# A change to a kernel

A Trainium2 kernel in raw Bass. Each change is traced through the code before it is run; then its result is given, and at the end why.

## The inputs

From the reference program:

~~~python
kernel_name = 'mk_recurrent_d2_jaxref_r8_34a7ce'
~~~

The reference program's inputs, by name, type and shape:

~~~text
L0_attn_x: float32 [4, 1024, 128]
L0_attn_k1: float32 [16, 128]
L0_attn_k2: float32 [16, 128]
L0_attn_k3: float32 [16, 128]
L0_attn_a1: float32 [16, 64, 1]
L0_attn_a2: float32 [16, 64, 1]
L0_attn_b1: float32 [16, 64, 1]
L0_attn_b2: float32 [16, 64, 1]
L0_attn_c: float32 [16, 64, 1]
L0_attn_value_weight: float32 [16, 128, 64]
L0_attn_output_weight: float32 [16, 128, 64]
L0_ffn_norm_w: float32 [128]
L0_ffn_w_macro: float32 [4, 128]
L0_ffn_w_micro: float32 [4, 2, 128]
L0_ffn_w1: float32 [8, 256, 128]
L0_ffn_w2: float32 [8, 128, 256]
L1_attn_rby: float32 [3]
L1_attn_Wq: float32 [128, 128]
L1_attn_bq: float32 [128]
L1_attn_Wk: float32 [128, 128]
L1_attn_bk: float32 [128]
L1_attn_Wv: float32 [128, 128]
L1_attn_bv: float32 [128]
L1_attn_Wo: float32 [128, 128]
L1_attn_bo: float32 [128]
L1_attn_ln_gamma: float32 [128]
L1_attn_ln_beta: float32 [128]
L1_ffn_wqkv: float32 [2, 128, 1536]
L1_ffn_q_scale: float32 [2, 64]
L1_ffn_k_scale: float32 [2, 64]
L1_ffn_wo: float32 [2, 512, 128]
L1_ffn_ln_g: float32 [2, 128]
L1_ffn_ln_b: float32 [2, 128]
L1_ffn_w1: float32 [2, 128, 682]
L1_ffn_b1: float32 [2, 682]
L1_ffn_w2: float32 [2, 341, 128]
L1_ffn_b2: float32 [2, 128]
~~~

## The kernel

This version passes the check below. Parts that the changes do not touch are left out, as marked.

~~~python
from contextlib import ExitStack
import numpy as np
import concourse.bass as bass
from concourse import mybir
from concourse.alu_op_type import AluOpType as ALU
ACT = mybir.ActivationFunctionType
F32 = mybir.dt.float32
BF16 = mybir.dt.bfloat16
I32 = mybir.dt.int32
AX = mybir.AxisListType.X
B, N, W = 4, 1024, 128
P = 128
T = N // P
HALF = 512
H0, A0 = 16, 64
NPOS = 64
HA = H0 * A0
CH = HA // P
E, F = 8, 256
NG, EPG = 4, 2
LOOPS = 2
# ... lines 22 to 27 stand in the diff
STACK = DK * 6
PIECES_M = 2
HALVES = 2 * NGRP
UNITS = HALVES * T
MPH = 32
AHEAD = MPH + 12
HL, DL, WIN = 8, 64, 64
# ... lines 35 to 45 left out
def build(nc, d, out):
    with ExitStack() as ctx:
        def sb(name, shape, dt=F32):
            return ctx.enter_context(nc.sbuf_tensor(name, shape, dt))
        def sem(name):
            return ctx.enter_context(nc.semaphore(name))
        PS = ctx.enter_context(nc.psum_tensor("PS", [P, 8, HALF], F32))
        def pair(i):
            return PS[:, i:i + 2, :].rearrange("p a n -> p (a n)")
# ... lines 55 to 64 stand in the diff
        rot_c = sb("rot_c", [P, DEPTH, T, 2, DL])
        rot_s = sb("rot_s", [P, DEPTH, T, 2, DL])
        sc = sb("sc", [P, 16])
        cq, ofac, epsr = sc[:, 0:1], sc[:, 1:2], sc[:, 2:3]
        bqc = sc[:, 4:5]
        gam = sb("gam", [P, W])
        x_in = sb("x_in", [P, T, W])
        xf = sb("xf", [P, T, W])
        s_at = sb("s_at", [P, T, W])
        zz = sb("zz", [P, T, W])
        x1 = sb("x1", [P, T, W])
        xn2 = sb("xn2", [P, T, W])
        tmp = sb("tmp", [P, T, W])
        tmp2 = sb("tmp2", [P, T, W])
        xa, s1 = s_at, zz
        xn = xn2
        xT = sb("xT", [P, N])
        st6 = sb("st6", [P, T, 6])
        mv = sb("mv", [P, T, 2])
        var = sb("var", [P, T])
        nr_y = sb("nr_y", [P, T])
        nr_t = sb("nr_t", [P, T])
        nmr = sb("nmr", [P, T])
        arena = sb("arena", [P, 22528])
        used = [0]
        def take(shape, dt=F32, at=None):
            n = int(np.prod(shape))
            words = n if dt == F32 else (n + 1) // 2
            if at is None:
                at = used[0]
                used[0] += words
            assert at + words <= 22528, (shape, at, words)
            v = arena[:, at:at + words]
            if dt == BF16:
                v = v.bitcast(BF16)
            names = " ".join(f"d{i}" for i in range(len(shape)))
            return v.rearrange(f"p ({names}) -> p {names}", **{f"d{i}": s for i, s in enumerate(shape)})
        nrow = take([N])
        u_a = take([2, N])
        u_k = take([2, N])
        sinb = take([2, N])
# ... lines 106 to 108 left out
        p2s = take([T, H0])
        band_f = take([2, KEYS])
        one_f = take([2, N], BF16)
        used[0] = 0
        cl = take([T, 48])
        ex = take([T, 48])
# ... lines 115 to 127 stand in the diff
        ym = take([4, T // 2, W])
        used[0] = l0_end
        lr = take([T, 12])
        re = take([T, 12])
# ... lines 132 to 143 left out
        xr0, xr0T = xf, x1[:].rearrange("p t w -> p (t w)")
        used[0] = 0
        QS = take([NGRP, 2, N], BF16)
        KS = take([NGRP, 2, N], BF16)
        vaug = take([T, H1, 32])
        pb_at = used[0]
        pb = take([8, N])
        at = pb_at
        qkf = take([2, N], F32, at); at += 2 * N
        qkr = take([2, N], F32, at); at += 2 * N
        qk3 = take([2, 3, N], BF16, at)
        on = tmp[:].rearrange("p t w -> p (t w)")
        den_t = tmp2[:].rearrange("p t w -> p (t w)")
        o_t = xT[:]
# ... lines 158 to 161 left out
        kT = take([4, WIN + N])
        qT = take([4, N])
# ... lines 164 to 171 left out
        after = used[0]
# ... lines 173 to 176 left out
        hT = take([N], F32, after + 4 * 2 * INNER)
        flat = [v[:].rearrange("p t w -> p (t w)") for v in (tmp, x_in, s_at, tmp2)]
        qk_a = part[0:2] + flat[0:2]
        qk_b = flat[2:4]
        qk_sq = part[2:4]
# ... lines 182 to 188 stand in the diff
        sh_ps hsh hcp_v hT_ps hT hT_late qkv_ps sq rotb rqe qkr kq_ps kq vl s_lps ml p_exp pn ssq ssq_ok rq0 rot vz ptd pt_ps pt o_lps olT ol_ps xf
        ffn_tile g_ps a_ps gl hg y2_ps xb gfin obuf
        cleared dve_step act_step arrive""".split()
        l0_names = names[1:names.index("xn2")]
        S = {n: sem(n) for n in names}
# ... lines 194 to 197 left out
            def link(ins):
                n[0] += 1
                ins.then_inc(s, 1)
                eng.wait_ge(s, n[0])
            return link
        up_ring = []
        for k in range(2 * LOOPS):
            for e in range(E):
                if k in (1, 2) and e == 3:
                    up_ring.append(("xT", k + 1, 0))
                if k in (1, 2) and e == 4:
                    up_ring.append(("rt", k + 1, 0))
# ... lines 210 to 225 left out
        def bc(v, shape, axis):
            return v.unsqueeze(axis).broadcast_to(shape)
# ... lines 228 to 232 left out
        def _(sp):
# ... lines 234 to 243 left out
            sp.sem_inc(S["out_gone"], 1)
            with sp.Fori(0, B) as b:
# ... lines 246 to 252 left out
                def load_group(g):
                    for r in range(2):
# ... lines 255 to 265 left out
                        sp.dma_start(KS[64 * r + STACK:64 * r + STACK + PIECES_M, g],
                                     d["scr_1"].rearrange("i (s n) -> i s n", n=N)).then_inc(S["qs_loaded%d" % g], 16)
                def load_max(h):
# ... lines 269 to 275 left out
                    rows = scr_m[h % 2].rearrange("i (s r n) -> r i s n", r=2, n=HALF)
                    for r in range(2):
                        sp.dma_start(QS[64 * r + STACK:64 * r + STACK + PIECES_M, g, :, HALF * hq:HALF * hq + HALF],
# ... lines 279 to 321 left out
                sp.sem_inc(go, 1)
                sp.wait_ge(out_done, b * 16 + 16)
                sp.sem_inc(S["out_gone"], 1)
            sp.wait_ge(x_loaded, 16 * (B + 1))
# ... lines 326 to 335 stand in the diff
                    half = slice(T // 2 * (k % 2), T // 2 * (k % 2) + T // 2)
                    for e in range(E - 1):
                        m = E * k + e
                        pool.wait_ge(S["ym"], m + 1)
# ... lines 340 to 344 left out
                pool.tensor_tensor(xa[:], xa[:], bc(res["bo"][:], [P, T, W], 1), ALU.add).then_inc(S["xab"], 1)
# ... lines 346 to 350 left out
                for l in range(DEPTH):
                    for t in range(T + 2):
# ... lines 353 to 357 left out
                        if t >= 2:
# ... lines 359 to 362 left out
                            pool.tensor_tensor(v, v, bc(rq[:, t - 2, HL:], [P, HL, DL], 2), ALU.mult)\
                                .then_inc(S["qkr"], 1)
                    if l == 0:
                        pool.wait_ge(S["x2"], T)
                        pool.tensor_tensor(s1[:], s1[:], bc(gam[:], [P, T, W], 1), ALU.mult).then_inc(S["s1"], 1)
                        pool.wait_ge(S["s1"], 1)
                        pool.tensor_tensor(s1[:], s1[:], bc(res["ln_beta"][:], [P, T, W], 1), ALU.add)\
# ... lines 370 to 372 left out
                    pool.tensor_tensor(tmp2[:], xf[:], bc(res["b2f"][:, l], [P, T, W], 1), ALU.add)\
# ... lines 374 to 376 left out
        def _(act):
            act.wait_ge(S0["dve0"], 1)
            for i in range(2):
                for c in range(CH):
                    n = i * CH + c
# ... lines 382 to 385 left out
            act.wait_ge(S0["u_ready"], 2 * CH + 1)
# ... lines 387 to 393 left out
            with act.Fori(0, B) as b:
                link = stepper(act, S["act_step"])
                for i in range(2):
                    act.wait_ge(S["xnT_ps"], 4 * i + 4)
# ... lines 398 to 424 stand in the diff
                            hf = (k + 1) % 2
                            act.wait_ge(S["xrT_ps"], 8 + 4 * k)
                            act.activation(xT[:, HALF * hf:HALF * hf + HALF], PS[:, up_bank("xT", k + 1, 0), :],
                                           ACT.Identity, scale=res["norm_w"][:, 0:1]).then_inc(S["xrT"], 1)
# ... lines 429 to 434 left out
                        if k in (1, 2) and e == 5:
                            half = slice(T // 2 * ((k + 1) % 2), T // 2 * ((k + 1) % 2) + T // 2)
# ... lines 437 to 443 left out
                for i in range(2):
                    act.wait_ge(S["xaT_ps"], 4 * i + 4)
                    act.copy(xT[:, i * HALF:i * HALF + HALF], PS[:, i, :]).then_inc(S["xaT"], 1)
                for qk in range(2):
                    act.wait_ge(S["q_ps" if qk == 0 else "k_ps"], 1)
                    if qk == 0:
                        act.activation(qkf[:, 0], pair(2), ACT.Identity, bias=bqc, scale=cq).then_inc(S["qkf"], 1)
                    else:
                        act.activation(qkf[:, 1], pair(4), ACT.Identity, bias=res["bk"][:, 0:1]).then_inc(S["qkf"], 1)
                for qk in range(2):
                    act.wait_ge(S["qkf"], qk + 1)
                    act.copy(qk3[:, qk, 0], qkf[:, qk]).then_inc(S["bf1"], 1)
                for qk in range(2):
                    act.wait_ge(S["r1"], qk + 1)
                    act.copy(qk3[:, qk, 1], qkr[:, qk]).then_inc(S["bf2"], 1)
                act.wait_ge(S["scr_w"], 16 * PARTS_W)
                for n in range(2 * UNITS + 3):
                    if n < 2 * UNITS:
# ... lines 462 to 464 left out
                        act.activation(pb[:, n % 8], pair(2 * (n % 2)), ACT.Exp).then_inc(S["p"], 1)
                    if n >= 16 and n % 16 == 2:
# ... lines 467 to 471 left out
                        act.copy(on[:, HALF * hq:HALF * hq + HALF], PS[:, 4, :]).then_inc(S["on"], 1)
                for l in range(DEPTH):
                    for i in range(2):
                        act.wait_ge(S["hT_ps"], 16 * l + 4 * i + 4)
                        act.copy(hT[0:64, i * HALF:i * HALF + HALF], PS[0:64, 1 + i, :]).then_inc(S["hT"], 1)
                    if l == 0:
                        act.wait_ge(S["cleared"], 3)
                    for t in range(T + 4):
# ... lines 480 to 488 left out
                        if t < T:
# ... lines 490 to 492 left out
                            act.activation(qk_sq[u % 2], pair(2 * (t % 2)), ACT.Square).then_inc(S["sq"], 1)
                            act.copy(vl[:, t], PS[:, 4 + t % 2, :]).then_inc(S["vl"], 1)
# ... lines 495 to 498 left out
                    for u in range(T + 4):
# ... lines 500 to 510 left out
                        if 2 <= u <= T + 1:
# ... lines 512 to 515 left out
                            act.copy(pt[:, m % 2, 0], PS[:, 4, :].rearrange("p (c n) -> p c n", c=4)).then_inc(S["pt"], 1)
                        if 3 <= u <= T + 2:
# ... lines 518 to 521 left out
                            act.copy(olT[:, q % 2], PS[:, 6, :].rearrange("p (c n) -> p c n", c=4))\
                                .then_inc(S["olT"], 1)
                    for i in range(2):
                        act.wait_ge(S["hT_ps"], 16 * l + 8 + 4 * i + 4)
                        act.activation(xT[:, i * HALF:i * HALF + HALF], PS[:, 1 + i, :], ACT.Identity,
# ... lines 527 to 539 left out
        def _(dve):
# ... lines 541 to 546 left out
            k0 = [1]
            def link(ins):
                k0[0] += 1
                ins.then_inc(S0["dve0"], 1)
# ... lines 551 to 556 stand in the diff
                for c in range(CH):
                    n = i * CH + c
                    if n >= 2:
                        dve.wait_ge(S0["sn"], n - 1)
                    a, o = pa[:, 2 * i, c:c + 1], pa[:, 2 * i + 1, c:c + 1]
                    link(dve.tensor_scalar(u_a[:, n % 2], nrow, a, o, ALU.mult, ALU.add))
                    link(dve.tensor_scalar(u_k[:, n % 2], u_a[:, n % 2], MAGIC, MAGIC, ALU.add, ALU.subtract))
                    dve.tensor_tensor(u_a[:, n % 2], u_a[:, n % 2], u_k[:, n % 2], ALU.subtract)\
# ... lines 565 to 569 left out
            link(dve.tensor_tensor(ang, bc(res["pos"][:], [P, T, W // 2], 2), bc(res["pe_base"][:], [P, T, W // 2], 1),
                                   ALU.mult))
            link(dve.tensor_scalar(ang_k, ang, 1.0 / TWO_PI, MAGIC, ALU.mult, ALU.add))
            link(dve.tensor_scalar(ang_k, ang_k, MAGIC, None, ALU.subtract))
# ... lines 574 to 592 left out
            for l in range(DEPTH):
                for qk in range(2):
                    if qk == 0:
                        link(dve.tensor_scalar(res["qk_scale"][:, l, 0], res["qk_scale"][:, l, 0], 8.0, None, ALU.mult))
                    link(dve.tensor_tensor(rot_c[:, l, :, qk], rot_src[:, :, 2 * qk],
                                           bc(res["qk_scale"][:, l, qk, 0], [P, T, DL], 1), ALU.mult))
                    link(dve.tensor_tensor(rot_s[:, l, :, qk], rot_src[:, :, 2 * qk + 1],
                                           bc(res["qk_scale"][:, l, qk, 1], [P, T, DL], 1), ALU.mult))
            dve.wait_ge(S0["p_ps"], 2 * CH)
            link(dve.tensor_copy(p1.rearrange("p t h -> p (t h)"), PS[:, 0, 0:T * H0]))
            dve.tensor_scalar(p2s.rearrange("p t h -> p (t h)"), PS[:, 1, 0:T * H0], 20.0, -20.0, ALU.min, ALU.max)\
# ... lines 604 to 624 left out
            def norm_apply(src, dst, done, ts=range(T)):
                for t in ts:
                    dve.tensor_scalar(dst[:, t], src[:, t], nr_y[:, t:t + 1], nmr[:, t:t + 1],
                                      ALU.mult, ALU.add).then_inc(done, 1)
# ... lines 629 to 634 left out
            with dve.Fori(0, B) as b:
# ... lines 636 to 647 left out
                def route_in(r, a, m_ps):
                    mac, mic = lr[:, a, 0:NG], lr[:, a, NG:12].rearrange("p t (g e) -> p t g e", e=EPG)
                    emac, emic = re[:, a, 0:NG], re[:, a, NG:12].rearrange("p t (g e) -> p t g e", e=EPG)
                    nt = a.stop - a.start
                    dve.wait_ge(S["rt"], r + 1)
                    dve.tensor_copy(lr[:, a].rearrange("p t c -> p (t c)"), m_ps).then_inc(S["rt_read"], 1)
                    dve.wait_ge(S["rt_read"], r + 1)
                    link(dve.tensor_reduce(rsm[:, a, 0], mac, AX, ALU.max))
                    link(dve.tensor_reduce(rsm[:, a, 1:5], mic, AX, ALU.max))
                    link(dve.tensor_tensor(emac, mac, bc(rsm[:, a, 0], [P, nt, NG], 2), ALU.subtract))
                    dve.tensor_tensor(emic, mic, bc(rsm[:, a, 1:5], [P, nt, NG, EPG], 3), ALU.subtract)\
                        .then_inc(S["rt_in"], 1)
                def route_out(r, a):
                    nt = a.stop - a.start
                    emac, emic = re[:, a, 0:NG], re[:, a, NG:12].rearrange("p t (g e) -> p t g e", e=EPG)
                    pmac, pmic = rp[:, a, 0:NG], rp[:, a, NG:12].rearrange("p t (g e) -> p t g e", e=EPG)
                    c1, c2, rk, sl_, sw_, um_, ue_ = cmp1[:, a], cmp2[:, a], rank[:, a], selw[:, a], sw[:, a], um[:, a], ue[:, a]
                    dve.wait_ge(S["rt_ex"], r + 1)
                    link(dve.tensor_reduce(rsm[:, a, 0], emac, AX, ALU.add))
                    link(dve.tensor_reduce(rsm[:, a, 1:5], emic, AX, ALU.add))
                    link(dve.reciprocal(rinv[:, a], rsm[:, a]))
                    link(dve.tensor_tensor(pmac, emac, bc(rinv[:, a, 0], [P, nt, NG], 2), ALU.mult))
                    link(dve.tensor_tensor(pmic, emic, bc(rinv[:, a, 1:5], [P, nt, NG, EPG], 3), ALU.mult))
                    sq4 = [P, nt, NG, NG]
                    link(dve.tensor_tensor(c1, bc(pmac, sq4, 2), bc(pmac, sq4, 3), ALU.is_gt))
                    link(dve.tensor_tensor(c2, bc(pmac, sq4, 2), bc(pmac, sq4, 3), ALU.is_equal))
                    link(dve.tensor_tensor(c2, c2, bc(res["before"][:], sq4, 1), ALU.mult))
                    link(dve.tensor_tensor(c1, c1, c2, ALU.add))
                    link(dve.tensor_reduce(rk, c1, AX, ALU.add))
                    link(dve.tensor_scalar(rk, rk, 2.0, None, ALU.is_lt))
                    link(dve.tensor_tensor(sl_, pmac, rk, ALU.mult))
                    link(dve.tensor_reduce(sw_, sl_, AX, ALU.add))
                    link(dve.tensor_scalar(sw_, sw_, 1e-9, None, ALU.add))
                    link(dve.reciprocal(sw_, sw_))
                    link(dve.tensor_tensor(sl_, sl_, bc(sw_, [P, nt, NG], 2), ALU.mult))
                    link(dve.tensor_reduce(um_, pmic, AX, ALU.max))
                    link(dve.tensor_scalar(ue_, um_, 1e-9, None, ALU.add))
                    link(dve.reciprocal(ue_, ue_))
                    link(dve.tensor_tensor(um_, um_, ue_, ALU.mult))
                    link(dve.tensor_tensor(sl_, sl_, um_, ALU.mult))
                    link(dve.tensor_tensor(first[:, a], pmic[:, :, :, 0], pmic[:, :, :, 1], ALU.is_ge))
                    link(dve.tensor_tensor(comb[:, a, :, 0], sl_, first[:, a], ALU.mult))
                    link(dve.tensor_tensor(comb[:, a, :, 1], sl_, comb[:, a, :, 0], ALU.subtract))
                dve.wait_ge(xn_tiles, b * T + T)
                rms_scales(xn, xr0, range(T))
                rms_apply(xn, xr0, range(T))
                dve.wait_ge(S["lg"], 1)
                lg = PS[:, 4, 0:T * 48].rearrange("p (t c) -> p t c", c=48)
                link(dve.tensor_tensor(cl[:, :, 0:16], lg[:, :, 0:16], p1[:], ALU.add))
# ... lines 697 to 704 stand in the diff
                    if t < T - 2:
                        link(ins)
                ins.then_inc(S["rs"], 1)
                link(dve.tensor_tensor(alpha, p2e[:], extra, ALU.mult))
                dve.wait_ge(S["den_ps"], 1)
# ... lines 710 to 740 stand in the diff
                    dve.wait_ge(S["ym"], m + 1)
                    dve.wait_ge(S["z"], m)
                    dve.tensor_tensor(zz[:, half], zz[:, half], ym[:, m % 4], ALU.add).then_inc(S["z"], 1)
                def gate(hf):
                    half = slice(T // 2 * hf, T // 2 * hf + T // 2)
                    dve.wait_ge(S["g0"], hf + 1)
                    link(dve.tensor_tensor(tmp[:, half], tmp[:, half], s_at[:, half], ALU.mult))
                    link(dve.tensor_tensor(x1[:, half], x_in[:, half], tmp[:, half], ALU.add))
                    ts = range(T // 2 * hf, T // 2 * hf + T // 2)
                    norm_scales(x1, 1e-5, ts)
                    norm_apply(x1, xn2, S["xn2"], ts)
                for k in range(2 * LOOPS):
                    for e in range(E):
                        m = E * k + e
                        half = slice(T // 2 * (k % 2), T // 2 * (k % 2) + T // 2)
# ... lines 756 to 760 left out
                        dve.tensor_tensor(ym[:, m % 4], PS[:, 4 + m % 4, :].rearrange("p (t w) -> p t w", w=W),
                                          bc(comb[:, half, e // EPG, e % EPG], [P, T // 2, W], 2), ALU.mult)\
# ... lines 763 to 765 left out
                        if k in (1, 2):
                            nh = (k + 1) % 2
                            ts = range(T // 2 * nh, T // 2 * nh + T // 2)
                            nx = slice(ts[0], ts[-1] + 1)
                            if e == 0:
                                dve.wait_ge(S["z"], E * k)
                                dve.wait_ge(S["out_gone"], 1)
                                rms_scales(zz, tmp2, ts)
                                rms_apply(zz, tmp2, ts)
                            if e == 4:
                                route_in(k, nx, PS[:, up_bank("rt", k + 1, 0), 0:T // 2 * 12])
                            if e == 5:
                                route_out(k, nx)
# ... lines 779 to 784 left out
                for qk in range(2):
                    dve.wait_ge(S["bf1"], qk + 1)
                    dve.tensor_tensor(qkr[:, qk], qkf[:, qk], qk3[:, qk, 0], ALU.subtract).then_inc(S["r1"], 1)
# ... lines 788 to 794 left out
                for qk in range(2):
                    dve.wait_ge(S["bf2"], qk + 1)
                    dve.tensor_tensor(qk3[:, qk, 2], qkr[:, qk], qk3[:, qk, 1], ALU.subtract).then_inc(S["bf3"], 1)
# ... lines 798 to 806 left out
                for h in range(HALVES):
                    for n in range(MPH):
                        t, hf, j = n // 8, n // 2 % 2, n // 4 % 2 * 2 + n % 2
# ... lines 810 to 839 left out
                for l in range(DEPTH):
# ... lines 841 to 843 left out
                    def rotate(t):
# ... lines 845 to 851 left out
                        shape = [P, 2, HL, DL]
# ... lines 853 to 890 left out
                    for u in range(T + 6):
                        n = T * l + u
                        if 2 <= u <= T + 1:
# ... lines 894 to 897 left out
                            dve.tensor_tensor(v, v, bc(rl[:, m % 3], [P, 2, 4, KEYS], 3), ALU.mult).then_inc(S["pn"], 1)
# ... lines 899 to 955 left out
        def _(pe):
            def mm(o, w, v, start=True, stop=True, **kw):
                return pe.matmul(o, w, v, start=start, stop=stop, **kw)
            pe.wait_ge(S0["w_loaded"], 16 * len(RESIDENT))
            for i in range(2):
                for c in range(CH):
                    n = i * CH + c
                    pe.wait_ge(S0["sn"], n + 1)
                    for t in range(T):
                        ins = mm(PS[:, i, H0 * t:H0 * t + H0], sinb[:, n % 2, P * t:P * t + P], res["c_blk"][:, c],
                                 start=(c == 0 and t == 0), stop=(c == CH - 1), skip_group_check=True)
                    ins.then_inc(S0["p_ps"], 1)
            pe.wait_ge(S0["p_read2"], 1)
            def transposes(src, bank, ready, done, base=0):
                for t in range(T):
                    if ready:
                        pe.wait_ge(S[ready], base + t + 1)
                    pe.transpose(PS[:, bank + t // 4, P * (t % 4):P * (t % 4) + P], src[:, t], ident[:])\
                        .then_inc(S[done], 1)
            with pe.Fori(0, B) as b:
                pe.wait_ge(xn_tiles, b * T + T)
                transposes(xn, 6, None, "xnT_ps")
                pe.wait_ge(S["xnT"], 2)
                for t in range(T):
# ... lines 980 to 1039 stand in the diff
                        if kind == "up":
                            pe.wait_ge(S["hs"], FC * k + c + 1)
                        elif kind == "xT":
                            pe.wait_ge(S["xrT"], k + 1)
                        else:
                            pe.wait_ge(S["rt_read"], k)
                def up(k, c):
                    hf = k % 2
                    up_free(up_at["up", k, c])
                    src = xr0T if k < 2 else xT
                    mm(PS[:, up_bank("up", k, c), :], res["w1e"][:, P * c:P * c + P],
                       src[:, HALF * hf:HALF * hf + HALF]).then_inc(S["up_ps"], 1)
                def down(k, e):
# ... lines 1053 to 1057 left out
                        pe.wait_ge(S["s"], T)
                    for t in range(T // 2):
                        for i in range(2):
                            c = 2 * e + i
# ... lines 1062 to 1068 stand in the diff
                    for e in range(E):
                        if k in (1, 2) and e == 3:
                            up_free(up_at["xT", k + 1, 0])
                            hf = (k + 1) % 2
                            for t in range(T // 2):
                                pe.wait_ge(S["xr"], 4 + 4 * k + t + 1)
                                pe.transpose(PS[:, up_bank("xT", k + 1, 0), P * t:P * t + P],
                                             tmp2[:, T // 2 * hf + t], ident[:]).then_inc(S["xrT_ps"], 1)
                        if k in (1, 2) and e == 4:
                            up_free(up_at["rt", k + 1, 0])
                            hf = (k + 1) % 2
                            pe.wait_ge(S["xrT"], k + 2)
                            for t in range(T // 2):
                                ins = mm(PS[:, up_bank("rt", k + 1, 0), 12 * t:12 * t + 12],
                                         xT[:, HALF * hf + P * t:HALF * hf + P * t + P], res["w_route"][:])
                            ins.then_inc(S["rt"], 1)
# ... lines 1085 to 1090 left out
                for i in range(2):
                    ins = mm(PS[:, 2 + i, :], res["wq"][:], xT[:, HALF * i:HALF * i + HALF])
                ins.then_inc(S["q_ps"], 1)
                for i in range(2):
                    ins = mm(PS[:, 4 + i, :], res["wk"][:], xT[:, HALF * i:HALF * i + HALF])
                ins.then_inc(S["k_ps"], 1)
                for t in range(T):
                    ins = mm(PS[:, 6 + t // 4, W * (t % 4):W * (t % 4) + W], xT[:, P * t:P * t + P], res["wv"][:])
# ... lines 1099 to 1108 left out
                def maxima(lo, hi):
                    for m in range(lo, min(hi, MPH * HALVES), 2):
                        h, n = m // MPH, m % MPH
                        g, hq = h // 2, h % 2
                        t, hf, s = n // 8, n // 2 % 2, n // 4 % 2
# ... lines 1114 to 1117 left out
                        q0 = HALF * hq + P * t
# ... lines 1119 to 1130 left out
                for n in range(2 * UNITS + 3):
# ... lines 1132 to 1145 left out
                    if n >= 3:
# ... lines 1147 to 1152 left out
                        for j in range(GH):
                            c = HALF * (j % 2) + HALF // 2 * i
                            ins = mm(PS[32 * j:32 * j + 32, 4, HALF // 2 * i:HALF // 2 * i + HALF // 2],
                                     vaug[:, k, GH * (h // 2) + j], pb[:, (2 * u + j // 2) % 8, c:c + HALF // 2],
                                     start=(k == 0 and i == 0), stop=(k == T - 1), tile_position=(0, 32 * j),
                                     skip_group_check=True)
# ... lines 1159 to 1166 left out
                for l in range(DEPTH):
# ... lines 1168 to 1195 left out
                    def scores(t):
# ... lines 1197 to 1199 left out
                        for r in range(2):
                            for b2 in range(2):
                                first = 0 if t == 0 and b2 == 0 else 1
                                mm(PS[64 * b2:64 * b2 + 64, 2 * (n % 2) + r, :].rearrange("p (c k) -> p c k", k=KEYS),
                                   identb[64 * r:64 * r + 64, 64 * r:64 * r + 64],
                                   bc(band[64 * r:64 * r + 64, first], [64, 4, KEYS], 1), stop=False,
                                   tile_position=(64 * r, 64 * b2))
# ... lines 1207 to 1226 left out
                    for u in range(T + 4):
# ... lines 1228 to 1230 left out
                        if 3 <= u <= T + 2:
# ... lines 1232 to 1239 left out
                            for c in range(4):
                                for b2 in range(2):
                                    for r in range(2):
                                        h = 2 * c + r
                                        ins = mm(PS[64 * r:64 * r + 64, 6, P * c + 64 * b2:P * c + 64 * b2 + 64],
                                                 (vl if b2 else vz)[:, t, DL * h:DL * h + DL],
                                                 pt[:, m % 2, r, c, 64 * b2:64 * b2 + 64], tile_position=(0, 64 * r))
                            ins.then_inc(S["o_lps"], 1)
                        if 2 <= u <= T + 1:
                            m = n - 2
                            pe.wait_ge(S["pn"], m + 1)
                            for r in range(2):
                                if m:
                                    pe.wait_ge(S["ptd" if r else "pt"], m)
                                for c in range(4):
                                    ins = pe.transpose(PS[:, 4 + r, P * c:P * c + P], pl[:, m % 3, r, c], ident[:])
                                ins.then_inc(S["pt_ps"], 1)
                        if 4 <= u <= T + 3:
# ... lines 1258 to 1261 left out
                            for c in range(4):
                                ins = mm(PS[:, 7, 0:W], olT[:, q % 2, c], res["wol"][:, l, c],
# ... lines 1264 to 1266 left out
                    mm(PS[:, 7, W:W + 64], shift[:], xf[:, T - 1, 64:W], stop=False)
                    mm(PS[:, 7, W:W + 64], shift_in[:], xf[:, T - 2, 64:W], start=False).then_inc(S["sh_ps"], 1)
                    transposes(s_at, 1, "ffn_tile", "hT_ps", base=T * l)
                    pe.wait_ge(S["hT"], 4 * l + 4)
                    def second(k):
                        pe.wait_ge(S["hg"], 3 * l + k + 1)
                        c, m = HC[k]
                        for t in range(T):
                            ins = mm(PS[:, 7 if t < 4 else 0, W * (t % 4):W * (t % 4) + W], hg[0:m, k, P * t:P * t + P],
                                     res["wf2"][0:m, l, k], start=(k == 0 and t % 4 == 0), stop=(k == 2),
                                     skip_group_check=True)
                            if k == 2 and t % 4 == 3:
                                ins.then_inc(S["y2_ps"], 1)
                    for i, (c, m) in enumerate(HC):
                        n = l * 3 + i
                        for part, bank, done, read in ((HID, 3, "g_ps", "gl"), (0, 5, "a_ps", "hg")):
                            if n:
                                pe.wait_ge(S[read], n)
                            for k in range(2):
                                ins = mm(PS[0:m, bank + k, :], res["wf1"][:, l, part + c:part + c + m],
                                         xT[:, HALF * k:HALF * k + HALF])
                            ins.then_inc(S[done], 1)
                        if i:
                            second(i - 1)
# ... lines 1291 to 1297 stand in the diff
    ("norm_w", (1,), F32), ("w_route", (12,), F32), ("w1e", (E * F,), F32), ("w2e", (FC, W), F32),
    ("rby", (3,), F32), ("wq", (W,), F32), ("wk", (W,), F32), ("wv", (W,), F32), ("wo1", (W,), F32),
    ("bq", (1,), F32), ("bk", (1,), F32), ("bv", (W,), F32), ("bo", (W,), F32),
    ("ln_gamma", (W,), F32), ("ln_beta", (W,), F32),
    ("wqkv", (DEPTH, 3 * INNER), F32), ("qk_scale", (DEPTH, 2, 2, DL), F32), ("wol", (DEPTH, 4, W), F32),
    ("ln_g", (DEPTH,), F32), ("ln_b", (DEPTH,), F32), ("wf1", (DEPTH, 2 * HID), F32), ("wf2", (DEPTH, 3, W), F32),
    ("b1a", (DEPTH * 3,), F32), ("b1g", (DEPTH * 3,), F32), ("b2f", (DEPTH, W), F32),
]
def constants():
    c = {}
# ... lines 1308 to 1315 stand in the diff
    c["shift_in"] = np.zeros((P, P), f)
    c["shift_in"][P - 1, 0] = 1
    q, k = np.arange(P)[:, None] % WIN, np.arange(KEYS)[None, :]
    seen = (k >= q) & (k <= q + WIN)
# ... lines 1320 to 1322 left out
    c["before"] = np.broadcast_to((g[None, :] < g[:, None]).astype(f), (P, NG, NG)).copy()
    c["pos"] = (np.arange(T)[None, :] * P + np.arange(P)[:, None]).astype(f)
    i_even = np.arange(0, W, 2).astype(f)
    c["pe_base"] = np.broadcast_to(np.power(f(10000.0), f(2.0) * i_even / f(W)).astype(f), (P, W // 2)).copy()
    c["nrow"] = np.broadcast_to(np.linspace(0.0, 1.0, N, dtype=f), (P, N)).copy()
    half = np.arange(0, DL, 2).astype(f)
    inv = (f(1.0) / np.power(f(10000.0), half / f(DL))).astype(f)
    t = np.arange(N).astype(f)
    fr = (t[:, None] * inv[None, :]).astype(np.float64)
    fr = np.concatenate([fr, fr], -1)
    base = ((half + f(0.4 * DL)) / f(1.4 * DL)).astype(np.float64)
    power = ((t - N // 2) / f(WIN // 2)).astype(np.float64)
    s = base[None, :] ** power[:, None]
    s = np.concatenate([s, s], -1)
    sign = np.concatenate([-np.ones(DL // 2), np.ones(DL // 2)])
# ... lines 1338 to 1340 left out
def layouts(i):
    f = np.float32
    def rows(v):
        return np.broadcast_to(np.asarray(v)[None], (P,) + np.asarray(v).shape).copy()
    def chunks(v, n):
        return np.ascontiguousarray(v.reshape((n, P) + v.shape[1:]).swapaxes(0, 1))
# ... lines 1347 to 1350 left out
    r["vw"] = a["L0_attn_value_weight"].transpose(1, 0, 2).reshape(W, HA)
    r["wo0"] = chunks(a["L0_attn_output_weight"].transpose(0, 2, 1).reshape(HA, W), CH)
    r["pos_ab"] = np.stack([a[f"L0_attn_{n}"].reshape(CH, P).T for n in ("a1", "b1", "a2", "b2")], 1)
    cb = np.zeros((P, CH, H0), f)
    cc = a["L0_attn_c"].reshape(H0, NPOS)
    for h in range(H0):
# ... lines 1357 to 1359 left out
    r["w_route"] = np.concatenate([a["L0_ffn_w_macro"], a["L0_ffn_w_micro"].reshape(E, W)], 0).T
# ... lines 1361 to 1400 left out
~~~

## The check

Each version is built for the chip and then run in the instruction-level simulator with its race detector on. The run must end, and the outputs must be finite and agree with the reference within bounds. A version can fail by a data race, a semaphore race, a deadlock, NaN or inf, wrong values, a read of memory that it has not written, or a refusal by the build. The simulator fills memory that was never written with NaN and refuses most reads of bytes that still belong to an earlier tile.

## Change 1, to the kernel above

~~~diff
--- before.py
+++ after.py
@@ -22,6 +22,7 @@
 FC = E * F // P
 H1, DK = 16, 8
 GH, NGRP = 4, 4
+PCS = 3
 PARTS_W = 6
 Q_STACK = (0, 0, 0, 1, 1, 2)
 K_STACK = ((0, 3), (3, 2), (5, 1))
@@ -55,10 +56,11 @@
         res = {}
         for name, shape, dt in RESIDENT:
             res[name] = sb(name, [P] + list(shape), dt)
-        ident, upper, last_row, ones = res["ident"], res["upper"], res["last_row"], res["ones"]
+        ident, upper, ones = res["ident"], res["upper"], res["ones"]
         shift, shift_in = res["shift"], res["shift_in"]
         identb = sb("identb", [P, P], BF16)
         band = sb("band", [P, 2, KEYS], BF16)
+        pick = sb("pickb", [P, H0], BF16)
         p1 = sb("p1", [P, T, H0])
         p2e = sb("p2e", [P, T, H0])
         pe_tok = sb("pe_tok", [P, T, W])
@@ -115,13 +117,19 @@
         rsum = take([T, H0])
         alpha = take([T, H0])
         den0 = take([T, H0])
-        Aw = take([T, H0])
-        Bw = take([T, H0])
-        cv = take([2, HA])
-        csb = take([2, HA])
-        ub = take([2, HA])
-        o_all = take([T, HA])
-        oT = take([2, CH, P])
+        rem = take([T, H0])
+        AB = take([2, T, H0])
+        rem2 = take([2, T, H0])
+        cross3 = take([T, PCS, H0], BF16)
+        AB3 = take([T, 2, 64], BF16)
+        cross3T = take([N], BF16)
+        AB3T = take([N], BF16)
+        vsb = take([2, N])
+        cv = take([2, N])
+        sm = take([2, N])
+        bsb = take([2, N])
+        ub = take([2, N])
+        oT = take([2, N])
         l0_end = used[0]
         used[0] = 0
         hs = take([8, HALF])
@@ -182,7 +190,7 @@
         used[0] = 4 * (WIN + N)
         gl = take([2, N])
         hg = take([3, N])
-        names = """out_gone xnT_ps xnT lg clipped ex rs den_ps ab v_ps cv u cum_ps csb t1 o oT_ps oT s_ps s
+        names = """out_gone xnT_ps xnT lg clipped ex c3 c3T_ps c3T rs den_ps ab ab3 ab3T_ps ab3T v_ps vsb x_ps cv sm bx_ps bsb ax_ps t1 ub o s_ps s
         xr xrT_ps xrT rt rt_read rt_in rt_ex up_ps hs y ym z g0 xn2
         xa xaT_ps xaT q_ps k_ps v1_ps qkf bf1 r1 bf2 bf3 vaug scr_w qs_loaded0 qs_loaded1 qs_loaded2 qs_loaded3 mx_ps mx mneg mT_ps msp m_scr m_row
         st_ps p pv on on_moved otn xab op_ps x2 s1
@@ -326,10 +334,18 @@
         @block.gpsimd
         def _(pool):
             with pool.Fori(0, B) as b:
-                for t in range(T):
-                    pool.wait_ge(S["t1"], t + 1)
-                    pool.wait_ge(S["u"], t + 1)
-                    pool.tensor_tensor(o_all[:, t], o_all[:, t], ub[:, t % 2], ALU.add).then_inc(S["o"], 1)
+                for c in range(CH + 1):
+                    if c >= 1:
+                        k = c - 1
+                        pool.wait_ge(S["t1"], k + 1)
+                        pool.wait_ge(S["ub"], k + 1)
+                        pool.tensor_tensor(oT[:, k % 2], oT[:, k % 2], ub[:, k % 2], ALU.add).then_inc(S["o"], 1)
+                    if c < CH:
+                        pool.wait_ge(S["vsb"], c + 1)
+                        pool.wait_ge(S["bsb"], c + 1)
+                        if c >= 2:
+                            pool.wait_ge(S["o"], c - 1)
+                        pool.tensor_tensor(ub[:, c % 2], vsb[:, c % 2], bsb[:, c % 2], ALU.mult).then_inc(S["ub"], 1)
                 pool.wait_ge(S["s"], T)
                 pool.memset(vaug[:, :, :, DK:32], 1.0).then_inc(S["cleared"], 1)
                 for k in range(2 * LOOPS):
@@ -398,27 +414,35 @@
                     act.copy(xT[:, i * HALF:i * HALF + HALF], PS[:, 6 + i, :]).then_inc(S["xnT"], 1)
                 act.wait_ge(S["clipped"], 1)
                 act.activation(ex, cl, ACT.Exp).then_inc(S["ex"], 1)
+                def move_v(c):
+                    act.wait_ge(S["v_ps"], c + 1)
+                    if c >= 2:
+                        act.wait_ge(S["cv"], c - 1)
+                        act.wait_ge(S["ub"], c - 1)
+                    act.copy(vsb[:, c % 2], pair(0)).then_inc(S["vsb"], 1)
                 for i in range(2):
                     act.wait_ge(S["xrT_ps"], 4 * i + 4)
                     act.activation(xr0T[:, i * HALF:i * HALF + HALF], PS[:, 6 + i, :], ACT.Identity,
                                    scale=res["norm_w"][:, 0:1]).then_inc(S["xrT"], 1)
-                for t in range(T):
-                    act.wait_ge(S["cum_ps"], t + 1)
-                    if t >= 2:
-                        act.wait_ge(S["t1"], t - 1)
-                    act.copy(csb[:, t % 2], pair(4 + 2 * (t % 2))).then_inc(S["csb"], 1)
-                    if t == 1:
+                act.wait_ge(S["c3T_ps"], 1)
+                act.copy(cross3T[0:PCS * H0], PS[0:PCS * H0, 2:4, :].rearrange("p a n -> p (a n)")).then_inc(S["c3T"], 1)
+                move_v(0)
+                act.wait_ge(S["ab3T_ps"], 1)
+                act.copy(AB3T, pair(4)).then_inc(S["ab3T"], 1)
+                move_v(1)
+                for c in range(CH):
+                    act.wait_ge(S["bx_ps"], c + 1)
+                    if c >= 2:
+                        act.wait_ge(S["ub"], c - 1)
+                    act.copy(bsb[:, c % 2], pair(4)).then_inc(S["bsb"], 1)
+                    if c + 2 < CH:
+                        move_v(c + 2)
+                    if c == 1:
                         act.wait_ge(S["rt_in"], 1)
                         act.activation(re, re, ACT.Exp).then_inc(S["rt_ex"], 1)
-                for t in range(T):
-                    act.wait_ge(S["oT_ps"], t + 1)
-                    if t >= 2:
-                        act.wait_ge(S["s_ps"], t - 1)
-                    act.copy(oT[:, t % 2].rearrange("p c n -> p (c n)"), pair(2 * (t % 2))).then_inc(S["oT"], 1)
-                    if t % 4 == 3:
-                        act.wait_ge(S["s_ps"], t + 1)
-                        act.copy(s_at[:, t - 3:t + 1].rearrange("p t w -> p (t w)"), PS[:, 4 + t // 4, :])\
-                            .then_inc(S["s"], 4)
+                act.wait_ge(S["s_ps"], CH)
+                for i in range(2):
+                    act.copy(s_at[:, 4 * i:4 * i + 4].rearrange("p t w -> p (t w)"), PS[:, 6 + i, :]).then_inc(S["s"], 4)
                 for k in range(2 * LOOPS):
                     for e in range(E):
                         if k in (1, 2) and e == 3:
@@ -551,6 +575,7 @@
                 dve.wait_ge(S0["dve0"], k0[0])
             link(dve.tensor_copy(identb[:], ident[:]))
             link(dve.tensor_copy(band[:], band_f))
+            link(dve.tensor_copy(pick[:], res["pick"][:]))
             pa = res["pos_ab"]
             link(dve.tensor_scalar(pa[:], pa[:], 1.0 / TWO_PI, None, ALU.mult))
             for i in range(2):
@@ -697,8 +722,13 @@
                 link(dve.tensor_scalar(cl[:, :, 16:48], lg[:, :, 16:48], 20.0, -20.0, ALU.min, ALU.max))
                 dve.tensor_scalar(cl[:, :, 0:16], cl[:, :, 0:16], 20.0, -20.0, ALU.min, ALU.max)\
                     .then_inc(S["clipped"], 1)
+                dve.memset(AB3[:, :, :, PCS * H0:], 0.0)
                 dve.wait_ge(S["ex"], 1)
                 cross, diag, extra = ex[:, :, 0:16], ex[:, :, 16:32], ex[:, :, 32:48]
+                link(dve.tensor_copy(cross3[:, :, 0], cross))
+                link(dve.tensor_tensor(rem, cross, cross3[:, :, 0], ALU.subtract))
+                link(dve.tensor_copy(cross3[:, :, 1], rem))
+                dve.tensor_tensor(cross3[:, :, 2], rem, cross3[:, :, 1], ALU.subtract).then_inc(S["c3"], 1)
                 link(dve.memset(rsum[:, 0], 0.0))
                 for t in range(T - 1):
                     ins = dve.tensor_tensor(rsum[:, t + 1], rsum[:, t], cross[:, t], ALU.add)
@@ -710,31 +740,29 @@
                 link(dve.tensor_tensor(den0, PS[:, 5, 0:T * H0].rearrange("p (t h) -> p t h", h=H0), alpha, ALU.mult))
                 link(dve.tensor_tensor(den0, den0, diag, ALU.add))
                 link(dve.reciprocal(den0, den0))
-                link(dve.tensor_tensor(Aw, alpha, den0, ALU.mult))
-                dve.tensor_tensor(Bw, diag, den0, ALU.mult).then_inc(S["ab"], 1)
-                dve.wait_ge(S["ab"], 1)
-                route_in(0, slice(0, T), PS[:, 4, T * 48:T * 60])
-                def heads(v):
-                    return v.rearrange("p (h a) -> p h a", a=A0)
-                full = [P, H0, A0]
-                for t in range(T + 1):
-                    if t < T:
-                        dve.wait_ge(S["v_ps"], t + 1)
-                        if t >= 2:
-                            dve.wait_ge(S["cum_ps"], t - 1)
-                            dve.wait_ge(S["o"], t - 1)
-                        v_ps = heads(pair(2 * (t % 2)))
-                        dve.tensor_tensor(heads(cv[:, t % 2]), v_ps, bc(cross[:, t], full, 2), ALU.mult)\
-                            .then_inc(S["cv"], 1)
-                        dve.tensor_tensor(heads(ub[:, t % 2]), v_ps, bc(Bw[:, t], full, 2), ALU.mult)\
-                            .then_inc(S["u"], 1)
-                    if t >= 1:
-                        k = t - 1
-                        dve.wait_ge(S["csb"], k + 1)
-                        dve.tensor_tensor(heads(o_all[:, k]), heads(csb[:, k % 2]), bc(Aw[:, k], full, 2), ALU.mult)\
-                            .then_inc(S["t1"], 1)
-                        if k == 1:
-                            route_out(0, slice(0, T))
+                link(dve.tensor_tensor(AB[:, 0], alpha, den0, ALU.mult))
+                link(dve.tensor_tensor(AB[:, 1], diag, den0, ALU.mult))
+                ab3 = [AB3[:, :, :, H0 * p:H0 * p + H0].rearrange("p t a h -> p a t h") for p in range(PCS)]
+                link(dve.tensor_copy(ab3[0], AB))
+                link(dve.tensor_tensor(rem2, AB, ab3[0], ALU.subtract))
+                link(dve.tensor_copy(ab3[1], rem2))
+                dve.tensor_tensor(ab3[2], rem2, ab3[1], ALU.subtract).then_inc(S["ab3"], 1)
+                for c in range(CH):
+                    dve.wait_ge(S["x_ps"], c + 1)
+                    dve.wait_ge(S["vsb"], c + 1)
+                    dve.tensor_tensor(cv[:, c % 2], vsb[:, c % 2], pair(2), ALU.mult).then_inc(S["cv"], 1)
+                    if c == 0:
+                        route_in(0, slice(0, T), PS[:, 7, 0:T * 12])
+                    dve.wait_ge(S["cv"], c + 1)
+                    dve.tensor_tensor_scan(sm[:, c % 2], ones[:, 0:1].broadcast_to([P, N]), cv[:, c % 2], 0.0,
+                                           ALU.mult, ALU.add).then_inc(S["sm"], 1)
+                    dve.wait_ge(S["sm"], c + 1)
+                    dve.wait_ge(S["ax_ps"], c + 1)
+                    if c >= 2:
+                        dve.wait_ge(S["s_ps"], c - 1)
+                    dve.tensor_tensor(oT[:, c % 2], sm[:, c % 2], pair(4), ALU.mult).then_inc(S["t1"], 1)
+                    if c == 2:
+                        route_out(0, slice(0, T))
                 def last_z(k):
                     half = slice(T // 2 * (k % 2), T // 2 * (k % 2) + T // 2)
                     m = E * k + E - 1
@@ -980,60 +1008,62 @@
                     ins = mm(PS[:, 4, 48 * t:48 * t + 48], xT[:, P * t:P * t + P], res["k123"][:])
                 ins.then_inc(S["lg"], 1)
                 transposes(xr0, 6, "xr", "xrT_ps")
-                def values(t):
-                    if t >= 2:
-                        pe.wait_ge(S["u"], t - 1)
+                def values(c):
+                    if c:
+                        pe.wait_ge(S["vsb"], c)
                     for hf in range(2):
-                        ins = mm(PS[:, 2 * (t % 2) + hf, :], xT[:, P * t:P * t + P],
-                                 res["vw"][:, HALF * hf:HALF * hf + HALF])
+                        ins = mm(PS[:, hf, :], res["vw"][:, P * c:P * c + P], xT[:, HALF * hf:HALF * hf + HALF])
                     ins.then_inc(S["v_ps"], 1)
+                def spread(bank, at, v, c, done):
+                    for hf in range(2):
+                        ins = mm(PS[:, bank + hf, :], bc(pick[at:at + PCS * H0, 2 * c:2 * c + 2], [PCS * H0, 2, A0], 2),
+                                 v[at:at + PCS * H0, HALF * hf:HALF * hf + HALF], tile_position=(at, 0))
+                    ins.then_inc(S[done], 1)
                 values(0)
-                values(1)
-                pe.wait_ge(S["xrT"], 2)
+                pe.wait_ge(S["c3"], 1)
                 for t in range(T):
-                    ins = mm(PS[:, 4, 48 * T + 12 * t:48 * T + 12 * t + 12], xr0T[:, P * t:P * t + P], res["w_route"][:])
-                ins.then_inc(S["rt"], 1)
+                    ins = mm(PS[0:PCS * H0, 2 + t // 4, P * (t % 4):P * (t % 4) + P],
+                             cross3[:, t].rearrange("p a h -> p (a h)"), identb[:])
+                ins.then_inc(S["c3T_ps"], 1)
                 pe.wait_ge(S["rs"], 1)
                 mm(PS[:, 5, 0:T * H0], upper[:], ex[:, :, 0:16], stop=False)
                 mm(PS[:, 5, 0:T * H0], ones[:], rsum, start=False).then_inc(S["den_ps"], 1)
+                pe.wait_ge(S["xrT"], 2)
                 for t in range(T):
-                    pe.wait_ge(S["cv"], t + 1)
-                    if t == 0:
-                        pe.wait_ge(S["ab"], 1)
-                        pe.wait_ge(S["rt_read"], 1)
-                    if t >= 2:
-                        pe.wait_ge(S["csb"], t - 1)
-                    bank = 4 + 2 * (t % 2)
-                    for hf in range(2):
-                        ins = mm(PS[:, bank + hf, :], upper[:], cv[:, t % 2, HALF * hf:HALF * hf + HALF], stop=(t == 0))
-                    if t:
-                        pe.wait_ge(S["csb"], t)
-                        for hf in range(2):
-                            ins = mm(PS[:, bank + hf, :], last_row[:],
-                                     csb[:, (t - 1) % 2, HALF * hf:HALF * hf + HALF], start=False)
-                    ins.then_inc(S["cum_ps"], 1)
-                    if t + 2 < T:
-                        values(t + 2)
-                def out_transposes(t):
-                    pe.wait_ge(S["o"], t + 1)
-                    if t == 1:
-                        pe.wait_ge(S["u"], T)
-                    if t >= 2:
-                        pe.wait_ge(S["oT"], t - 1)
-                    for c in range(CH):
-                        ins = pe.transpose(PS[:, 2 * (t % 2) + c // 4, P * (c % 4):P * (c % 4) + P],
-                                           o_all[:, t, P * c:P * c + P], ident[:])
-                    ins.then_inc(S["oT_ps"], 1)
-                out_transposes(0)
-                pe.wait_ge(S["csb"], T)
+                    ins = mm(PS[:, 7, 12 * t:12 * t + 12], xr0T[:, P * t:P * t + P], res["w_route"][:])
+                ins.then_inc(S["rt"], 1)
+                pe.wait_ge(S["c3T"], 1)
+                spread(2, 0, cross3T, 0, "x_ps")
+                pe.wait_ge(S["ab3"], 1)
                 for t in range(T):
-                    if t + 1 < T:
-                        out_transposes(t + 1)
-                    pe.wait_ge(S["oT"], t + 1)
-                    for c in range(CH):
-                        ins = mm(PS[:, 4 + t // 4, W * (t % 4):W * (t % 4) + W], oT[:, t % 2, c], res["wo0"][:, c],
-                                 start=(c == 0), stop=(c == CH - 1))
+                    ins = mm(PS[:, 4 + t // 4, P * (t % 4):P * (t % 4) + P],
+                             AB3[:, t].rearrange("p a h -> p (a h)"), identb[:])
+                ins.then_inc(S["ab3T_ps"], 1)
+                values(1)
+                pe.wait_ge(S["ab3T"], 1)
+                spread(4, 64, AB3T, 0, "bx_ps")
+                def out_product(c):
+                    pe.wait_ge(S["o"], c + 1)
+                    for t in range(T):
+                        ins = mm(PS[:, 6 + t // 4, W * (t % 4):W * (t % 4) + W], oT[:, c % 2, P * t:P * t + P],
+                                 res["wo0"][:, c], start=(c == 0 and t % 4 == 0), stop=(c == CH - 1),
+                                 skip_group_check=True)
                     ins.then_inc(S["s_ps"], 1)
+                pe.wait_ge(S["rt_read"], 1)
+                for c in range(CH):
+                    pe.wait_ge(S["bsb"], c + 1)
+                    spread(4, 0, AB3T, c, "ax_ps")
+                    if c + 1 < CH:
+                        pe.wait_ge(S["cv"], c + 1)
+                        spread(2, 0, cross3T, c + 1, "x_ps")
+                    if c + 2 < CH:
+                        values(c + 2)
+                    if c >= 1:
+                        out_product(c - 1)
+                    if c + 1 < CH:
+                        pe.wait_ge(S["t1"], c + 1)
+                        spread(4, 64, AB3T, c + 1, "bx_ps")
+                out_product(CH - 1)
                 def up_free(i):
                     if i >= 4:
                         kind, k, c = up_ring[i - 4]
@@ -1062,7 +1092,9 @@
                             ins = mm(PS[:, 4 + m % 4, W * t:W * t + W],
                                      hs[:, (2 * m + i) % 8, P * t:P * t + P], res["w2e"][:, c], start=(i == 0), stop=(i == 1))
                     ins.then_inc(S["y"], 1)
-                pe.wait_ge(S["oT"], T)
+                pe.wait_ge(S["vsb"], CH)
+                pe.wait_ge(S["cv"], CH)
+                pe.wait_ge(S["t1"], CH)
                 for k in range(2 * LOOPS):
                     if k >= 2:
                         pe.wait_ge(S["xrT"], k + 1)
@@ -1291,7 +1323,7 @@
                     second(2)
                 meet(pe, b)
 RESIDENT = [
-    ("ident", (P,), F32), ("upper", (P,), F32), ("last_row", (P,), F32), ("ones", (P,), F32),
+    ("ident", (P,), F32), ("upper", (P,), F32), ("pick", (H0,), F32), ("ones", (P,), F32),
     ("shift", (P,), F32), ("shift_in", (P,), F32), ("before", (NG, NG), F32),
     ("pos", (T,), F32), ("pe_base", (W // 2,), F32),
     ("k123", (48,), F32), ("vw", (HA,), F32), ("wo0", (CH, W), F32), ("pos_ab", (4, CH), F32), ("c_blk", (CH, H0), F32),
@@ -1308,8 +1340,10 @@
     f = np.float32
     c["ident"] = np.eye(P, dtype=f)
     c["upper"] = np.triu(np.ones((P, P), f))
-    c["last_row"] = np.zeros((P, P), f)
-    c["last_row"][P - 1] = 1
+    c["pick"] = np.zeros((P, H0), f)
+    for base in (0, 64):
+        for p in range(PCS):
+            c["pick"][base + H0 * p:base + H0 * p + H0] = np.eye(H0, dtype=f)
     c["ones"] = np.ones((P, P), f)
     c["zero"] = np.zeros((1, 64), f)
     c["shift"] = np.eye(P, k=1, dtype=f)
~~~

### Trace

1. Hunks in order.
- Constant `PCS = 3`. `last_row` is dropped, and bf16 `pick` [P,16] is added in SBUF.
- Arena: `Aw, Bw, csb, o_all` go; `rem, AB, rem2, cross3, AB3, cross3T, AB3T, vsb, sm, bsb` come; `cv, ub` stay [2,1024] and `oT` becomes [2,1024].
- Names: `u cum_ps csb oT_ps oT` go; thirteen come (`c3 … ub`).
- Pool: product and add per chunk c.
- ACT: `cross3T`, `AB3T`, `vsb`, `bsb`, and `s_at` from banks 6,7.
- DVE: `pick` copy, bf16 splits, `cv`, scan, `t1`; `route_in` reads bank 7.
- PE: channel-major values in banks 0,1; x in 2,3; bx/ax in 4,5; output in 6,7.
- PE waits before the expert loop; RESIDENT and constants.

2. Arena words: cl 0–384, ex –768, rsum/alpha/den0 –1152, rem –1280, AB –1536, rem2 –1792, cross3 –1984, AB3 –2496, cross3T –3008, AB3T –3520, vsb –5568, cv –7616, sm –9664, bsb –11712, ub –13760, oT –15808. The old end by the same count is 17792, so `l0_end` falls. SBUF also loses `last_row`. Space closes.

3. Does `hs` (0–4096) or `ym` (4096–6144) overwrite live data? They cover cross3T, AB3T, vsb and part of cv, and all that lies before them. PE ends with `out_product(CH - 1)`, which waits `o` >= 8; Pool's eighth `o` follows `ub` 8, so Pool's reads of vsb are done. `pe.wait_ge(S["t1"], CH)` and `cv` cover DVE. Expert outputs come only after that. `vaug` (8192–12288) lies over sm, bsb and ub; Pool's memset waits `s` >= 8, which follows `s_ps` 8 and all `t1`. Closed.

4. Contents of the splits. `cross3[:, :, 0..2]` holds three bf16 pieces per token; each dependent DVE step uses `link`, and the last raises `c3`. The matmul with `cross3[:, t]` as [128,48] against `identb` gives rows 16p+h in `PS[0:48, 2..3]`. For `AB3` [T,2,64], the view `p t a h -> p a t h` matches `AB` [2,T,16]. Who writes columns 48:64, read as weights? `dve.memset(AB3[:, :, :, PCS * H0:], 0.0)`. It has no increment, so is PE ordered behind it? It precedes a wait on `ex` and many DVE instructions up to `ab3`. The Trainium skill's PSUM page calls the VectorE queue strict FIFO, and its VectorE page says an unheld next op may start early; here many linked instructions follow, each waited for, so the first linked completion comes behind the memset in the in-order pipe. No DVE instruction reads those columns. Closed on the printed lines.

5. `spread`. The weights are `pick[at:at+48, 2c:2c+2]` broadcast to [48,2,64], which is M = 128; column m selects head 2c + m//64. `vw` columns 128c.. hold the same two heads of 64. `pick` has an identity at 16p + h for bases 0 and 64, so three pieces sum exactly to fp32 level. At 64 the rows 64..111 of `AB3T` are B, and at 0 rows 0..47 are A. Partitions 48..63 of `cross3T` are never read. Both operands are bf16 and start on the same partition; row tile 64 with K=48 starts at a legal position. The weight operand has two free dims with step 0 inside; an element step along the partition is encodable, though whether the builder's wrapper takes it is not shown.

6. Row-tile collision in banks 4,5: bx uses row tile 64 and ax row tile 0. The Trainium skill's PSUM page warns that two row tiles writing one bank together collide. Here `pe.wait_ge(S["bsb"], c + 1)` comes before ax, and bsb's copy waited for `bx_ps`. The next bx follows `pe.wait_ge(S["t1"], c + 1)`, whose DVE read waited for `ax_ps`. The first bx follows `ab3T`. Closed.

7. Prologue banks. `lg` (bank 4) is read before `clipped`; `AB3T` matmuls come after `ab3`, which follows the `den0` read of bank 5. `rt` lands in bank 7 columns 0:96 after `xrT` >= 2, so the old transposes have been copied. Output into bank 7 starts after `rt_read` >= 1. x in 2,3 waits `c3T`. Values(1) waits `vsb` 1.
ACT order c3T, move_v(0), AB3T, move_v(1) meets PE order c3T_ps, den, rt, x, ab3T_ps, values(1), bx: no cycle.

8. Loop c=0: ACT bsb 1, PE ax 1. DVE cv 1, route_in (rt is 1), sm 1, t1 1. PE x 2 after cv 1, values(2) after vsb 2, bx 2 after t1 1. ACT move_v(2) needs v_ps 3, cv 1 and ub 1; Pool ub 1 needs only vsb 1 and bsb 1. Runs.

9. c=1: Pool adds k=0 (o 1), then ub 2 after bsb 2. PE out_product(0) on o 1, s_ps 1. ACT bsb 2, move_v(3) on ub 2 and cv 2, then `rt_in` and `rt_ex`. c=2: DVE needs x_ps 3, vsb 3, ax_ps 3, s_ps 1; ax 3 needs bsb 3, which ACT reaches after `rt_ex`. `route_out` then waits `rt_ex` 1. Runs.
c=7: bsb 8 needs ub 6; x and bx stop at 8; PE out_product(6), then (7) on o 8; Pool's trip c=8 supplies it from t1 8 and ub 8.

10. Slot reuse. `vsb`: both readers are waited on in move_v. `bsb`: ub >= c-1. `ub`: o >= c-1. `oT`: s_ps >= c-1. `cv`: the scan of c-2 was waited through `sm`. Is `sm` overwritten while `t1` of c-2 reads? `x_ps` >= c+1 was raised after PE had waited t1 >= c-1. Closed. PSUM pairs 0 and 2 are guarded by `vsb` and `cv`.

11. Values. The scan computes 1·state + cv over tokens in order, an inclusive sum like `upper` plus the carry. The result A·cum + B·v equals the old form. It takes two SBUF inputs, both from partition 0. Each DVE product from PSUM has only one PSUM input. Pool touches only SBUF. The output group uses `start=(c == 0 and t % 4 == 0)`: the flag clears each bank once, the other three column ranges find clear bits and overwrite, then c=1..7 accumulate. `s` rises by 4 twice, to 8.

12. Expert handover: `down` waits `S["s"], T`, but its condition is in left-out lines; y needs banks 6,7 as well as 4,5. If it is met at the first `down`, it covers all four. Removed names are absent from every printed line. Semaphores grow by eight; the printed list is under the 256 on the core, of which some are reserved. `w_loaded` still counts RESIDENT, whose length is the same.

13. No fault was followed to a failure. The riskiest new accesses are the ax/bx exchanges in banks 4,5, closed by `pe.wait_ge(S["bsb"], c + 1)` and `pe.wait_ge(S["t1"], c + 1)`. What remains is the builder's view of the broadcast weight operand, the unsignalled memset and the unseen setup lines. The forecast is a pass.

Verdict before the run: it passes the check (chance of passing: 77 in 100).

### Result

The version was refused by the build.

~~~text
AssertionError: matmul: the stationary operand (lhsT) lowers to [[16, 48], [1, 2], [0, 64]], which must be a [K, M] pattern with exactly one free dimension (got 3 dims including the partition dim); slice or rearrange lhsT so its free dims merge (the compiler back end: "RHS AP can only have one free dimension")
  line 983, in build: @block.tensor
  line 1036, in _: spread(2, 0, cross3T, 0, "x_ps")
  line 1019, in spread: ins = mm(PS[:, bank + hf, :], bc(pick[at:at + PCS * H0, 2 * c:2 * c + 2], [PCS * H0, 2, A0], 2),
  line 986, in mm: return pe.matmul(o, w, v, start=start, stop=stop, **kw)
~~~

## Trying a fix

`spread` passes `bc(pick[at:at + PCS * H0, 2 * c:2 * c + 2], [PCS * H0, 2, A0], 2)` as stationary operand. In the message `[16, 48]` is the partition dim: row pitch 16 of `pickb`, PCS * H0 = 48 rows. `[1, 2]` is the two heads, `[0, 64]` the repeat over A0. Steps 1 and 0 cannot merge, so two free dims remain where one is allowed. Step 5 left that question open; the change's broadcast set it off. Every `spread` call shares it; the other printed stationary operands of the change merge. The repair can supply `pick` with each column stored 64 times: [P, HA] bf16, 512 arena words after `oT`, since free space outside the arena is not shown. Arena bytes are reused, so DVE refills it each batch before `c3`.

~~~diff
--- before.py
+++ after.py
@@ -61,5 +61,4 @@
         identb = sb("identb", [P, P], BF16)
         band = sb("band", [P, 2, KEYS], BF16)
-        pick = sb("pickb", [P, H0], BF16)
         p1 = sb("p1", [P, T, H0])
         p2e = sb("p2e", [P, T, H0])
@@ -131,4 +130,5 @@
         ub = take([2, N])
         oT = take([2, N])
+        pick = take([HA], BF16)
         l0_end = used[0]
         used[0] = 0
@@ -576,5 +576,4 @@
             link(dve.tensor_copy(identb[:], ident[:]))
             link(dve.tensor_copy(band[:], band_f))
-            link(dve.tensor_copy(pick[:], res["pick"][:]))
             pa = res["pos_ab"]
             link(dve.tensor_scalar(pa[:], pa[:], 1.0 / TWO_PI, None, ALU.mult))
@@ -723,5 +722,6 @@
                 dve.tensor_scalar(cl[:, :, 0:16], cl[:, :, 0:16], 20.0, -20.0, ALU.min, ALU.max)\
                     .then_inc(S["clipped"], 1)
-                dve.memset(AB3[:, :, :, PCS * H0:], 0.0)
+                link(dve.tensor_copy(pick.rearrange("p (h a) -> p h a", a=A0), bc(res["pick"][:], [P, H0, A0], 2)))
+                link(dve.memset(AB3[:, :, :, PCS * H0:], 0.0))
                 dve.wait_ge(S["ex"], 1)
                 cross, diag, extra = ex[:, :, 0:16], ex[:, :, 16:32], ex[:, :, 32:48]
@@ -1017,5 +1017,5 @@
                 def spread(bank, at, v, c, done):
                     for hf in range(2):
-                        ins = mm(PS[:, bank + hf, :], bc(pick[at:at + PCS * H0, 2 * c:2 * c + 2], [PCS * H0, 2, A0], 2),
+                        ins = mm(PS[:, bank + hf, :], pick[at:at + PCS * H0, P * c:P * c + P],
                                  v[at:at + PCS * H0, HALF * hf:HALF * hf + HALF], tile_position=(at, 0))
                     ins.then_inc(S[done], 1)
~~~

Columns P * c to P * c + P are one contiguous run, so the stationary operand has one free dim. `pick` takes words 15808 to 16320, below the old `l0_end` of 17792. Its linked copy precedes `c3`, on which PE waits before any `spread`; the `AB3` memset is now linked too. Risks are the left-out batch barrier, which likely frees those words as it does `cl`, and faults the build refusal hid. A pass is likelier than not. Chance of passing: 77 in 100.

The patched version passed the check.

The pass confirms that a contiguous `pick` slice is accepted and that its 512 arena words are refilled safely under the check; it was not run on a chip. The patch cures the fault for the check. The forecast's batch barrier rests on left-out lines. The cost is a DVE copy in each batch. The linked `AB3` memset adds order that no run shows to be needed.

## Why change 1 failed

The rule comes from the build's message: the stationary operand of a matmul must lower to exactly one free dimension. Two free dims that each count more than one merge only if the outer step equals the inner step times the inner count; with a broadcast inner step of 0 that product is 0, and the outer step was not. Before the change, the same places used plain slices such as `upper[:]` and `xT[:, P * t:P * t + P]`, which met the rule.

On a chip. The build refuses this version, so no program exists and nothing reaches a chip.

The trace in hindsight. Step 5 stopped short, and the forecast of step 13 was false. Step 5 formed the right pattern, "[48,2,64]", and reasoned that "an element step along the partition is encodable". It then left "whether the builder's wrapper takes it" unsettled, and step 13 forecast a pass over it. That an element step can be encoded for operands in general does not settle the case of stationary weights, which the message holds to one free dimension.

The printed code hinted at the special case. Multi-dim and broadcast patterns in `mm` stand in the third argument, as in `bc(band[64 * r:64 * r + 64, first], [64, 4, KEYS], 1)` and `ex[:, :, 0:16]`. Apart from the failing line, the printed second arguments are plain slices or merge to one free dim, for example `cross3[:, t].rearrange("p a h -> p (a h)")`. The merge test was not made.

As for step 4's closure of the unsignalled `dve.memset(AB3[:, :, :, PCS * H0:], 0.0)`, the first build stopped before the simulator, and the patched version links that memset. The arena sums of step 2 recount correctly for the version before the repair, and so does the semaphore growth of eight.

To carry over. When a change makes a broadcast or multi-dim view the stationary operand of a matmul, write out its lowered steps and counts and test whether the free dims merge into one. Patterns accepted for the moving operand do not show that the stationary one is legal.
